# A change to a kernel

A Trainium2 kernel in raw Bass. Each change is traced through the code before it is run; then its result is given, and at the end why.

## The inputs

From the reference program:

~~~python
kernel_name = 'mk_seq_postln_d1_jaxref_r8_41af75'
~~~

The reference program's inputs, by name, type and shape:

~~~text
L0_attn_hidden_states: float32 [8, 512, 128]
L0_attn_W_in: float32 [512, 128]
L0_attn_conv_w: float32 [256, 4]
L0_attn_conv_b: float32 [256]
L0_attn_log_dt: float32 [256]
L0_attn_log_A_real: float32 [256, 8]
L0_attn_A_imag: float32 [256, 8]
L0_attn_C_re: float32 [256, 8]
L0_attn_C_im: float32 [256, 8]
L0_attn_D: float32 [256]
L0_attn_W_out: float32 [128, 256]
L0_ffn_gate_w: float32 [8, 128]
L0_ffn_gate_b: float32 [8]
L0_ffn_expert_bias: float32 [8]
L0_ffn_w1: float32 [8, 128, 512]
L0_ffn_b1: float32 [8, 512]
L0_ffn_w2: float32 [8, 512, 128]
L0_ffn_b2: float32 [8, 128]
~~~

## The kernel

This version passes the check below. Parts that the changes do not touch are left out, as marked.

~~~python
import math
from contextlib import ExitStack
import numpy as np
import concourse.bass as bass
from concourse import mybir
F32 = mybir.dt.float32
I32 = mybir.dt.int32
U32 = mybir.dt.uint32
ALU = mybir.AluOpType
ACT = mybir.ActivationFunctionType
AX = mybir.AxisListType
P = 128
BATCH, SEQ, DM = 8, 512, 128
CHAN, STATES, TAPS = 256, 8, 4
EXPERTS, DFF = 8, 512
TOKENS = BATCH * SEQ
CHUNK = P
CHUNKS = SEQ // CHUNK
TILES = TOKENS // P
PAIRS = TILES // 2
GH = 8
STRIPS, STRIP = 4, 32
PAIR = GH // STRIPS
GROUPS = CHAN // GH
LAGS = CHUNKS - 1
SCOLS = LAGS * BATCH
KLEN = CHUNK + 1
KROW = 2 * CHUNK
BLOCKS = TILES + EXPERTS - 1
# ... lines 30 to 35 left out
KINDS = EXPERTS + 1
# ... lines 37 to 48 left out
MAGIC = float(1.5 * 2 ** 23)
TWO_PI = 6.2831850
QUARTER = float(math.pi / 2)
# ... lines 52 to 63 stand in the diff
ROWS_RING, OUT_RING, STAGE_RING, DEEP = 12, 8, 4, 4
X1_RING = 8
assert EARLY_BLOCKS == ROWS_RING and BLOCKS == 3 * ROWS_RING + 3
def wait_past(engine, semaphore, count):
    if not isinstance(count, int) or count > 0:
        engine.wait_ge(semaphore, count)
def wait_apart(engine, semaphore, count):
# ... lines 71 to 77 stand in the diff
    toeplitz = bass.AP(kext.tensor, 0, [[1, P], [KROW, CHAN], [1, CHUNK]])
# ... lines 79 to 81 left out
    with ctx:
        def sb(name, shape, dt=F32):
            return ctx.enter_context(nc.sbuf_tensor(name, shape, dt))
        def sem(name):
            return ctx.enter_context(nc.semaphore(name))
        banks = ctx.enter_context(nc.psum_tensor("banks", [P, 8 * 512], F32))
        bank = [banks[:, i * 512:(i + 1) * 512] for i in range(8)]
        def backwards(i, at, count):
            return bass.AP(banks[:, :].tensor, i * 512 + at, [[8 * 512, P], [CHUNK, count], [-1, CHUNK]])
        X = sb("X", [P, CHAN, TILES])
        Z = sb("Z", [P, CHAN, TILES])
        BR = sb("BR", [P, 3 * 4096])
        CR = sb("CR", [P, GROUPS * KLEN])
        TR = sb("TR", [P, T_SLOTS * GH * CHUNK])
        RE = sb("RE", [P, 4096 + 3840])
# ... lines 97 to 106 stand in the diff
        XT = sb("XT", [P, A_BATCH, XPAD + SEQ])
        Win = sb("Win", [P, 2 * CHAN])
        Wx = sb("Wx", [P, TAPS, CHAN])
        cbias = sb("cbias", [P, CHAN])
        BC = Wx[:, :, :].rearrange("p t c -> p (t c)").rearrange("p (k m c) -> p k m c", k=2, m=4)
        V = Win[:, 0:2 * GH * SCOLS].rearrange("p (k h c) -> p k h c", k=2, h=GH)
        empties = TR[:, 1024:1024 + FILL_ROWS * ROW]
        cw_row = TR[0:1, 5120:5120 + TAPS * CHAN]
        one_row = TR[0:1, 6144:6144 + P]
        prm = EN[:, 2816:2976].rearrange("p (i g) -> p i g", i=5)
        sm = EN[:, 2048:2816].rearrange("p (i g) -> p i g", i=24)
# ... lines 118 to 130 stand in the diff
        ones = EN[:, 2048:2176]
        w_out_d = cbias[:, :]
        centre = sb("centre", [P, DM + EXPERTS])
# ... lines 134 to 140 stand in the diff
        empty_block = RW[:, 2304:2304 + ROW]
# ... lines 142 to 151 left out
        def late(at, shape, dt=F32):
# ... lines 153 to 160 left out
        back = EN[:, 2608:2608 + KINDS]
        base = EN[:, 2624:2624 + KINDS]
# ... lines 163 to 182 left out
        WS = stage_home[:, 0:STAGE_RING * DFF].rearrange("p (s c) -> p s c", s=STAGE_RING)
        HT = stage_home[:, 2048:2048 + DEEP * DFF].rearrange("p (s c) -> p s c", s=DEEP)
        XsT = stage_home[:, 4096:4096 + DEEP * P].rearrange("p (s c) -> p s c", s=DEEP)
        est = stage_home[:, 4608:4608 + DEEP * 6].rearrange("p (s c) -> p s c", s=DEEP)
# ... lines 187 to 194 stand in the diff
        s_late = sem("late_weights_loaded")
        s_xt = [sem(f"batch_loaded{k}") for k in range(A_BATCH)]
        s_pad = sem("padding_zeroed")
# ... lines 198 to 204 left out
        s_cwb = sem("conv_weights_broadcast")
        s_cb = sem("conv_bias_loaded")
        s_wx = sem("conv_weights_ready")
        s_const = sem("constants_ready")
# ... lines 209 to 214 left out
        s_dec = sem("decay_rates_ready")
        s_rat = sem("ratio_ready")
        s_atan = sem("arctan_ready")
# ... lines 218 to 238 stand in the diff
        s_yt = sem("product_copied")
# ... lines 240 to 242 left out
        s_z = sem("z_ready")
        s_bt = sem("state_turns_ready")
        s_bw = sem("state_turns_step")
        s_bs = sem("state_sines_ready")
# ... lines 247 to 252 left out
        s_yc = sem("mixer_output_copied")
# ... lines 254 to 317 left out
        def stage_weights(queue, n, e):
            wait_past(queue, s_up, n - (STAGE_RING - 1))
            queue.dma_start(WS[:, n % STAGE_RING, :], w1.rearrange("e d f -> (e d) f")[bass.ds(e * P, P), :])\
                 .then_inc(s_ws[n % STAGE_RING], 16)
# ... lines 322 to 332 stand in the diff
            sp.dma_start(dskip[:, :], d_skip).then_inc(s_late, 16)
            sp.dma_start(gwT[:, :], gate_w_t).then_inc(s_late, 16)
            sp.dma_start(gbias[:, 0, :], gate_b.to_broadcast([P, EXPERTS])).then_inc(s_late, 16)
            sp.dma_start(gbias[:, 1, :], expert_bias.to_broadcast([P, EXPERTS])).then_inc(s_late, 16)
            sp.wait_ge(s_dec, 2)
            sp.dma_start(rows_dram[0, :].rearrange("(n g) -> n g", g=GROUPS), sm[:, AR, :]).then_inc(s_rows, 16)
            sp.dma_start(rows_dram[1, :].rearrange("(n g) -> n g", g=GROUPS), sm[:, TURNS, :]).then_inc(s_rows, 16)
# ... lines 340 to 346 left out
            rows_of = slots_dram.rearrange("(p n) c -> p (n c)", p=P).rearrange("p (t q) -> p t q", t=FILL_TURNS)
# ... lines 348 to 354 stand in the diff
                filled += turns
            sp.wait_ge(s_kx, 3)
            sp.dma_start(kext.rearrange("(j p) c -> p j c", p=P), Kx[:, :, :]).then_inc(s_kd, 16)
            sp.wait_ge(s_kd, 16)
            sp.wait_ge(s_fill, 16 * len(FILLS))
            def load_toeplitz(r, k):
                group = r * T_SLOTS + k
# ... lines 362 to 370 stand in the diff
                    load_toeplitz(r, k)
            sp.wait_ge(s_y, GROUPS + 1)
            sp.dma_start(B1, b1).then_inc(s_b1, 16)
            sp.dma_start(W2.rearrange("p e q -> p (e q)"), w2).then_inc(s_ew, 16)
            sp.dma_start(B2.rearrange("p e d -> p (e d)"), b2.to_broadcast([P, EXPERTS * DM])).then_inc(s_ew, 16)
# ... lines 376 to 379 left out
            def load_slots(n, row):
                slot, turn = n % ROWS_RING, n // ROWS_RING
# ... lines 382 to 396 left out
            for g in range(4, BLOCKS, 4):
# ... lines 398 to 402 left out
                rows = table_values(sp, first_row, g, last_row)
# ... lines 404 to 408 left out
                sp.wait_ge(s_out[k], 16 * ((BLOCKS - 1 - k) // OUT_RING + 1))
# ... lines 410 to 416 stand in the diff
            nc.gpsimd.memset(YT[:, 1, 64:], 0.0).then_inc(s_yt0, 1)
# ... lines 418 to 437 left out
            def group_tables(r, k):
# ... lines 439 to 441 left out
                falls = decay.rearrange("p m (s n g) -> p (m s) n g", s=STRIPS, g=GROUPS)[:, :, :, one].rearrange("p m n g -> p m (n g)")
                nc.gpsimd.tensor_tensor(
# ... lines 444 to 450 stand in the diff
                pairs = view.rearrange("p (q r) -> p r q", r=2)
                for r, at, step in ((0, first_up, step_up), (1, first_down, step_down)):
                    nc.gpsimd.iota(pairs[:, r, :], [[step, EXPERTS // 2]], base=at, channel_multiplier=0,
                                   allow_small_or_imprecise_dtypes=True)
# ... lines 455 to 461 left out
            for r, step in ((0, P), (1, -P)):
                nc.gpsimd.iota(row_steps[:, :, 0:EXPERTS].rearrange("p b (q r) -> p r b q", r=2)[:, r, :, :],
# ... lines 464 to 470 stand in the diff
                group_tables(0, k)
            with pool.Fori(1, GROUPS // 2) as r:
# ... lines 473 to 525 left out
        def _(act):
# ... lines 527 to 530 left out
            nc.scalar.activation(sm[:, DT, :], prm[:, LOG_DT, :], ACT.Exp).then_inc(s_yt, LEAD)
            nc.scalar.activation(sm[:, EA, :], prm[:, LOG_A, :], ACT.Exp).then_inc(s_exp1, 1)
            act.wait_ge(s_dec, 1)
# ... lines 534 to 608 stand in the diff
                nc.scalar.activation(BC[:, k, LAGS, :], Ctab[:, bass.ds(g, 1), 1:KLEN].rearrange("p g j -> p (g j)"),
                                     ACT.Copy).then_inc(s_cc, 1)
# ... lines 611 to 621 stand in the diff
                part = Z[:, bass.ds(r * 2 * GH, 2 * GH), :].rearrange("p c t -> p (c t)")
                nc.scalar.activation(part, part, ACT.Silu).then_inc(s_zs, 1)
# ... lines 624 to 709 left out
        def _(dve):
            steps = [0]
            def done(instruction):
                steps[0] += 1
                instruction.then_inc(s_vstep, 1)
                dve.wait_ge(s_vstep, steps[0])
            tt = nc.vector.tensor_tensor
            ts = nc.vector.tensor_scalar
            stt = nc.vector.scalar_tensor_tensor
# ... lines 719 to 726 left out
            nc.vector.tensor_copy(v(TURNS), v(AI)).then_inc(s_dec, 2)
            done(ts(smt[:, 1, :], v(AI), 0.5, None, ALU.mult))
# ... lines 729 to 746 stand in the diff
                    row = turns_row[:, half * 1024:half * 1024 + 1024].rearrange("p (s q) -> p s q", s=2)
                    part = Btab[:, LAG_ORDER[i] - 1, half * 2:half * 2 + 2, :, :, :].rearrange("p s r n g -> p s r (n g)")
                    cosine, sine = part[:, :, 0, :], part[:, :, 1, :]
                    if step:
                        dve.wait_ge(s_bw, i * 6 + ((step - 1) * 2 + half + 1))
                    if step == 0:
# ... lines 753 to 762 stand in the diff
            done(ts(phase[:, :], phase[:, :], 0.25, 0.25, ALU.mult, ALU.add))
# ... lines 764 to 776 left out
            done(tt(v(T1), v(T1), v(T2), ALU.subtract))
# ... lines 778 to 783 stand in the diff
# ... lines 784 to 794 left out
            ts(v(T3), v(T1), 1.0, None, ALU.add).then_inc(s_rat, 1)
# ... lines 796 to 798 left out
# ... lines 799 to 805 stand in the diff
                done(ts(v(T2), v(PHI), -2.0, about, ALU.mult, ALU.add))
# ... lines 807 to 814 left out
            dve.wait_ge(s_const, 1)
            ts(v(PHI), v(PHI), phase[:, :], None, ALU.add).then_inc(s_phi, 1)
# ... lines 817 to 819 left out
# ... lines 820 to 866 stand in the diff
            for j in range(2):
                nc.vector.tensor_copy(Kx[:, j:j + 1, 0:CHUNK], backwards(j, CHUNK - 1, 1))\
# ... lines 869 to 881 stand in the diff
                wait_past(dve, s_y, g)
                shape = [P, STRIPS, PAIR, SCOLS]
                stt(V[:, k, :, :].rearrange("p (s h) c -> p s h c", s=STRIPS),
                    bank[6 + k][:, 0:PAIR * SCOLS].rearrange("p (h c) -> p h c", h=PAIR).unsqueeze(1).to_broadcast(shape),
                    sm[:, AMP, bass.ds(g, 1)],
                    mask8[:, :].rearrange("p (s h) -> p s h", s=STRIPS).unsqueeze(3).to_broadcast(shape), ALU.mult, ALU.mult)\
# ... lines 888 to 899 stand in the diff
            tt(gbias[:, 2, :], gbias[:, 0, :], gbias[:, 1, :], ALU.add).then_inc(s_ctr, 1)
# ... lines 901 to 1079 left out
                        experts = table_values(dve, bexp, new + 1, EXPERTS - 1)
# ... lines 1081 to 1137 stand in the diff
                xg = XG[:, k % 2, :, :]
                out_s = s[:, 0:PAIR * SCOLS].rearrange("p (h c) -> p h c", h=PAIR)
                pe.wait_ge(s_xg, g + 1)
                pe.wait_ge(s_bc, g + 1)
                pe.wait_ge(s_v, g + (LEAD - 1))
                for lag in range(LAGS):
                    cols = SCOLS - lag * BATCH
                    for strip in range(STRIPS):
                        at = slice(strip * STRIP, (strip + 1) * STRIP)
                        last = mm(out_s[at, :, lag * BATCH:], BC[:, k % 2, lag, at],
                                  xg[:, strip * PAIR:(strip + 1) * PAIR, 0:cols], start=(lag == 0), stop=(lag == LAGS - 1))
                last.then_inc(s_s, 1)
            def convolve(r, k):
# ... lines 1151 to 1156 left out
                for h in range(GH):
                    at, part = h // 4 * P, h % 4 * TILES
                    last = mm(yt[part:part + TILES, at:at + P], xg[:, h, :], Tring[:, k, h, :], start=True, stop=True)
                last.then_inc(s_tm, 1)
            def finish(r, k):
# ... lines 1162 to 1164 left out
                pe.wait_ge(s_yc, g + (LEAD - 1))
# ... lines 1166 to 1168 left out
                pe.wait_ge(s_v, g + (LEAD + 1))
# ... lines 1170 to 1185 stand in the diff
            finish(GROUPS // T_SLOTS - 1, T_SLOTS - 1)
            pe.wait_ge(s_gw, 1)
            pe.wait_ge(s_wo, 16)
            for j in range(2):
                last = mm(bank[3][:, j * (DM + EXPERTS):(j + 1) * (DM + EXPERTS)], w_out_d[:, j * P:j * P + P], centre[:, :],
# ... lines 1191 to 1288 left out
            up(tail, 2)
# ... lines 1290 to 1296 stand in the diff
    import concourse.bacc as _bacc
# ... lines 1298 to 1300 left out
    def by_group(x):
        return x.reshape((GH, GROUPS) + x.shape[1:]).swapaxes(0, 1).reshape(x.shape)
    def by_state(x):
        x = x.reshape(STRIPS, PAIR, GROUPS, STATES).transpose(0, 1, 3, 2).reshape(STRIPS, 1, PAIR * STATES, GROUPS)
        return _np.concatenate([x, x], axis=1).reshape(P, GROUPS)
    hidden = a["L0_attn_hidden_states"]
    w_in = a["L0_attn_W_in"]
    laid = {
        "hidden_t": hidden.transpose(2, 0, 1),
# ... lines 1310 to 1315 stand in the diff
        "d_skip": by_group(a["L0_attn_D"]).reshape(2, P).T,
# ... lines 1317 to 1330 left out
        args.append(nc.dram_tensor(name, x.shape, _mybir.dt.from_np(x.dtype), kind="ExternalInput").ap())
# ... lines 1332 to 1335 left out
~~~

## The check

Each version is built for the chip and then run in the instruction-level simulator with its race detector on. The run must end, and the outputs must be finite and agree with the reference within bounds. A version can fail by a data race, a semaphore race, a deadlock, NaN or inf, wrong values, a read of memory that it has not written, or a refusal by the build. The simulator fills memory that was never written with NaN and refuses most reads of bytes that still belong to an earlier tile.

## Change 1, to the kernel above

~~~diff
--- before.py
+++ after.py
@@ -52,12 +52,13 @@
 TURN = float(1.0 / (2.0 * math.pi))
 T_SLOTS = 8
 LAG_ORDER = (3, 1, 2)
-X_BANKS, Z_BANKS = (4, 5, 0, 1), (2, 3, 6, 7)
+X_BANKS, Z_BANKS, CHANNEL_BANKS, TURN_BANKS = (4, 5), (2, 3), (0, 1), (6, 7)
+BY_TIME, BY_CHANNEL = (0, 2, 4, 6), (1, 3, 5, 7)
+STRIDE, STEPS = 16, CHUNK // 16 + 1
+C_COLS = STEPS + STRIDE
 LEAD = 3
 A_BATCH = 4
 XPAD = TAPS - 1
-FIRST = 2 * GH
-EARLY = 14
 UP_BANKS, SLOT_BANKS, DOWN_BANKS = (0, 1, 4, 5), (2, 3), (6, 7)
 AHEAD = 2
 HT_LEAD, F1_LEAD = 3, 2
@@ -71,7 +72,7 @@
     if not isinstance(count, int) or count > 0:
         engine.wait_ge(semaphore, count)
         engine.nop(nofuse=True)
-def build(nc, hidden_t, w_in_t, conv_w, conv_b, states, d_skip, w_out, gate_w_t,
+def build(nc, hidden_t, w_in_t, conv_w, conv_b, conv_columns, states, d_skip, w_out, gate_w_t,
           gate_b, expert_bias, w1, b1, w2, b2, out):
     kext = nc.dram_tensor("kernel_rows", [CHAN, KROW], F32).ap()
     rows_dram = nc.dram_tensor("decay_and_turns", [2, P * GROUPS], F32).ap()
@@ -97,10 +98,14 @@
         RW, EN = RE[:, 0:4096], RE[:, 4096:]
         Btab = BR[:, :].rearrange("p (m s r n g) -> p m s r n g", m=3, s=STRIPS, r=2, g=GROUPS)
         Ctab = CR[:, :].rearrange("p (g j) -> p g j", g=GROUPS)
-        turnsC = BR[:, 0:GROUPS * KLEN].rearrange("p (g j) -> p g j", g=GROUPS)
-        wholeC = BR[:, GROUPS * KLEN:GROUPS * KLEN + 16 * KLEN].rearrange("p (g j) -> p g j", g=16)
+        C_SIZE = GROUPS * C_COLS
+        decayC = BR[:, 4096:4096 + C_SIZE].rearrange("p (g i) -> p g i", g=GROUPS)
+        wavesC = BR[:, 4096 + C_SIZE:4096 + 3 * C_SIZE].rearrange("p (q g i) -> p q g i", q=2, g=GROUPS)
+        sineC, cosineC = wavesC[:, 0, :, :], wavesC[:, 1, :, :]
         Tring = TR[:, :].rearrange("p (s h u) -> p s h u", s=T_SLOTS, h=GH)
         Sel = TR[:, 0:1024].rearrange("p (g c) -> p g c", g=GROUPS)
+        partC = [TR[:, at:at + 1024].rearrange("p (g a b) -> p g a b", g=GROUPS // 4, b=STRIDE) for at in (1984, 3008)]
+        convolved = TR[:, 6144:8192].rearrange("p (s j u) -> p s j u", s=2, j=2)
         decay_row = RW[:, 0:2048]
         turns_row = RW[:, 2048:4096]
         decay = RE[:, 0:3 * 2048].rearrange("p (m c) -> p m c", m=LAGS)
@@ -118,13 +123,14 @@
         smt = EN[:, 3584:3584 + 2 * GROUPS].rearrange("p (i g) -> p i g", i=2)
         quarter = sb("quarter", [P, 1])
         tau = sb("tau", [P, LAGS])
-        jrow = EN[:, 2976:2976 + KLEN]
+        jrow = EN[:, 2976:2976 + C_COLS]
         phase = sb("phase", [P, 1])
         epscol = sb("epscol", [P, 1])
         mask16 = sb("mask16", [P, 2 * GH])
         mask8 = sb("mask8", [P, GH])
         Kx = TR[:, 4096:4096 + 2 * KROW].rearrange("p (j c) -> p j c", j=2)
         dskip = sb("dskip", [P, 2])
+        columns = sb("columns", [P, 2, TAPS + 1])
         ident = sb("ident", [P, P])
         LATE = 2048 + 384
         before = Win[:, 2 * GH * SCOLS:]
@@ -134,7 +140,7 @@
         Wo = Wx[:, :, :].rearrange("p t c -> p (t c)")[:, 0:2 * (DM + EXPERTS)].rearrange("p (j c) -> p j c", j=2)
         gwT = sb("gwT", [P, EXPERTS])
         gbias = sb("gbias", [P, 3, EXPERTS])
-        XG = EN[:, 2816:3328].rearrange("p (k h t) -> p k h t", k=2, h=GH)
+        XG = EN[:, 2816:3328].rearrange("p (k t h) -> p k h t", k=2, h=GH)
         YT = EN[:, 3328:3840].rearrange("p (k c) -> p k c", k=2)
         GT = RW[:, 0:2048].rearrange("p (s k c) -> p s k c", s=2, k=4)
         square = RW[:, 2048:2048 + DM]
@@ -187,8 +193,12 @@
         emv = stage_home[:, 4640:4640 + DEEP * 2].rearrange("p (s c) -> p s c", s=DEEP)
         esd = stage_home[:, 4648:4648 + DEEP]
         ers = stage_home[:, 4652:4652 + DEEP]
-        x_pairs = X[:, :, :].rearrange("p c (h j b) -> p c h j b", h=2, b=BATCH)
-        z_pairs = Z[:, :, :].rearrange("p c (h j b) -> p c h j b", h=2, b=BATCH)
+        x_groups, z_groups = [home[:, :, :].rearrange("p c t -> p (c t)").rearrange(
+            "p (g q b h) -> p q g b h", g=GROUPS, q=CHUNKS, b=BATCH) for home in (X, Z)]
+        def pair_of(home, batch, half):
+            return home[:, half * 2:half * 2 + 2, :, batch, :]
+        def by_groups(bank):
+            return bank.rearrange("p (j g h) -> p j g h", j=2, h=GH)
         s_params = sem("params_loaded")
         s_win = sem("w_in_loaded")
         s_cw = sem("conv_loaded")
@@ -218,21 +228,30 @@
         s_hyp = sem("hypotenuse_ready")
         s_rows = sem("rows_written")
         s_rowl = sem("rows_broadcast")
+        s_columns = sem("conv_columns_loaded")
+        s_cd = sem("c_products_laid_out")
         s_ce = sem("c_decay_ready")
-        s_cl = sem("c_turns_laid_out")
         s_phi = sem("c_phase_ready")
+        s_cf = sem("c_fraction_step")
         s_ct = sem("c_turns_ready")
         s_cs = sem("c_sines_ready")
+        s_cw2 = sem("c_waves_ready")
+        s_cq = [sem("c_vector_step"), sem("c_pool_step")]
         s_c = sem("c_table_ready")
         s_sel0 = sem("selectors_zeroed")
         s_sel = sem("selectors_ready")
         s_kp = sem("kernel_rows_summed")
         s_kx = sem("kernel_rows_ready")
         s_kd = sem("kernel_rows_stored")
-        s_a = sem("projection_ready")
+        s_zp = sem("gates_projected")
+        s_xp = sem("x_projected_by_time")
+        s_xc = sem("x_projected_by_channel")
+        s_last_tap = sem("last_tap_ready")
+        s_tap = sem("tap_added")
+        s_cv = sem("convolved_by_channel")
+        s_xtr = sem("convolved_transposed")
+        s_te = sem("convolved_kept")
         s_xb = sem("x_biased")
-        s_xfirst = sem("first_channels_biased")
-        s_zlast = sem("last_gates_projected")
         s_silu = sem("silu_table_loaded")
         s_xg = sem("group_input_ready")
         s_tm = sem("toeplitz_multiplied")
@@ -322,11 +341,28 @@
         def load_batch(queue, b):
             slot = b % A_BATCH
             queue.dma_start(XT[:, slot, XPAD:], hidden_t[:, b, :]).then_inc(s_xt[slot], 16)
+        def c_table(engine, maths, quarter):
+            which = quarter // 2
+            step, turn = s_cq[which], quarter % 2
+            part = slice(quarter * (GROUPS // 4), (quarter + 1) * (GROUPS // 4))
+            shape = [P, GROUPS // 4, STEPS - 1, STRIDE]
+            table = Ctab[:, part, 0:CHUNK].rearrange("p g (a b) -> p g a b", b=STRIDE)
+            other = partC[which]
+            def at_step(wave):
+                return wave[:, part, 0:STEPS - 1].unsqueeze(3).to_broadcast(shape)
+            def in_step(wave):
+                return wave[:, part, STEPS:].unsqueeze(2).to_broadcast(shape)
+            maths.tensor_tensor(other, at_step(cosineC), in_step(sineC), ALU.mult).then_inc(step, 1)
+            maths.tensor_tensor(table, at_step(sineC), in_step(cosineC), ALU.mult).then_inc(step, 1)
+            maths.tensor_copy(Ctab[:, part, CHUNK], sineC[:, part, STEPS - 1])
+            engine.wait_ge(step, turn * 2 + 2)
+            maths.tensor_tensor(table, table, other, ALU.add).then_inc(s_c, 1)
         block = ctx.enter_context(nc.Block(no_gpsimd_drain=True))
         @block.sync
         def _(sp):
             sp.dma_start(prm[:, :, :], states).then_inc(s_params, 16)
             sp.dma_start(cw_row[:, :], conv_w.rearrange("t c -> (t c)").unsqueeze(0)).then_inc(s_cw, 16)
+            sp.dma_start(columns[:, :, :], conv_columns).then_inc(s_columns, 16)
             for b in range(2, A_BATCH):
                 load_batch(sp, b)
             sp.dma_start(cbias[:, :], conv_b.to_broadcast([P, CHAN])).then_inc(s_cb, 16)
@@ -348,7 +384,10 @@
             filled = 0
             for b in range(A_BATCH, BATCH):
                 turns = FILLS[b - A_BATCH]
-                sp.wait_ge(s_a, (b - A_BATCH) * 2 + 2)
+                old = b - A_BATCH
+                if old in BY_TIME:
+                    sp.wait_ge(s_xp, BY_TIME.index(old) * 2 + 2)
+                sp.wait_ge(s_zp, old * 2 + 2)
                 load_batch(sp, b)
                 sp.dma_start(rows_of[:, filled:filled + turns, :],
                              empties.unsqueeze(1).to_broadcast([P, turns, FILL_ROWS * ROW])).then_inc(s_fill, 16)
@@ -362,9 +401,12 @@
                 if not isinstance(r, int):
                     sp.wait_ge(s_tm, group - (T_SLOTS - 1))
                 sp.dma_start(Tring[:, k, :, :], toeplitz[:, bass.ds(group * GH, GH), :]).then_inc(s_t[k], 16)
-            for k in range(T_SLOTS):
+            for k in range(T_SLOTS - 2):
                 load_toeplitz(0, k)
-            sp.wait_ge(s_xb, PAIRS)
+            sp.wait_ge(s_xtr, len(BY_CHANNEL) * 2)
+            for k in range(T_SLOTS - 2, T_SLOTS):
+                load_toeplitz(0, k)
+            sp.wait_ge(s_xb, len(BY_TIME) * 2)
             sp.dma_start(w_out_d, w_out).then_inc(s_wo, 16)
             with sp.Fori(1, GROUPS // T_SLOTS) as r:
                 for k in range(T_SLOTS):
@@ -410,7 +452,9 @@
         @block.gpsimd
         def _(pool):
             nc.gpsimd.memset(XT[:, :, 0:XPAD], 0.0).then_inc(s_pad, 1)
-            nc.gpsimd.iota(jrow[:, :], [[1, KLEN]], base=0, channel_multiplier=0, allow_small_or_imprecise_dtypes=True)
+            nc.gpsimd.iota(jrow[:, 0:STEPS], [[STRIDE, STEPS]], base=0, channel_multiplier=0,
+                           allow_small_or_imprecise_dtypes=True)
+            nc.gpsimd.iota(jrow[:, STEPS:], [[1, STRIDE]], base=0, channel_multiplier=0, allow_small_or_imprecise_dtypes=True)
             nc.gpsimd.iota(tau[:, :], [[CHUNK, LAGS]], base=CHUNK - 1, channel_multiplier=-1,
                            allow_small_or_imprecise_dtypes=True)\
               .then_inc(s_pad, 1)
@@ -444,7 +488,20 @@
                     BC[:, k, 0:LAGS, :].rearrange("p m (s r n) -> p (m s) r n", s=STRIPS, r=2),
                     Btab[:, :, :, :, :, one].rearrange("p m s r n g -> p (m s) r (n g)"),
                     falls.unsqueeze(2).to_broadcast([P, LAGS * STRIPS, 2, PAIR * STATES]), ALU.mult).then_inc(s_bc, 1)
-            pool.wait_ge(s_c, 2)
+            pool.wait_ge(s_dec, 2)
+            pool.wait_ge(s_pad, 2)
+            for i, table in ((AR, decayC), (TURNS, sineC)):
+                nc.gpsimd.tensor_tensor(table, jrow.unsqueeze(1).to_broadcast([P, GROUPS, C_COLS]),
+                                        sm[:, i, :].unsqueeze(2).to_broadcast([P, GROUPS, C_COLS]), ALU.mult).then_inc(s_cd, 1)
+            def c_waves():
+                pool.wait_ge(s_ce, 1)
+                pool.wait_ge(s_cs, 2)
+                nc.gpsimd.tensor_tensor(wavesC, wavesC, decayC.unsqueeze(1).to_broadcast([P, 2, GROUPS, C_COLS]), ALU.mult)\
+                  .then_inc(s_cw2, 1)
+                pool.wait_ge(s_cw2, 1)
+            c_waves()
+            c_table(pool, nc.gpsimd, 2)
+            c_table(pool, nc.gpsimd, 3)
             nc.gpsimd.memset(ones, 1.0)
             nc.gpsimd.iota(erow, [[-1, EXPERTS]], base=EXPERTS, channel_multiplier=0, allow_small_or_imprecise_dtypes=True)
             def up_or_down(view, first_up, step_up, first_down, step_down):
@@ -464,7 +521,7 @@
                                [[step, BLOCKS + 1], [0, EXPERTS // 2]], base=0, channel_multiplier=0,
                                allow_small_or_imprecise_dtypes=True)
             nc.gpsimd.iota(brow, [[1, BLOCKS + 1]], base=0, channel_multiplier=0, allow_small_or_imprecise_dtypes=True)
-            pool.wait_ge(s_a, PAIRS)
+            pool.wait_ge(s_xp, len(BY_TIME) * 2)
             pool.wait_ge(s_bs, LAGS * 2)
             pool.wait_ge(s_be, LAGS)
             for k in range(2):
@@ -534,75 +591,84 @@
             nc.scalar.activation(sm[:, TH, :], sm[:, AR, :], ACT.Tanh, scale=0.5).then_inc(s_tanh, 1)
             act.wait_ge(s_ang, 1)
             nc.scalar.activation(smt[:, :, :], smt[:, :, :], ACT.Sin, scale=TWO_PI).then_inc(s_sin1, 1)
-            def c_decay(groups):
-                for g in groups:
-                    last = nc.scalar.activation(Ctab[:, g, :], jrow[:, :], ACT.Exp, scale=sm[:, AR, g:g + 1])
-                last.then_inc(s_ce, 1)
+            def last_tap(i):
+                for j in range(2):
+                    act.wait_ge(s_xc, i * 2 + (j + 1))
+                    wait_past(act, s_xtr, (i - 1) * 2)
+                    nc.scalar.activation(convolved[:, i % 2, j, :], bank[CHANNEL_BANKS[j]], ACT.Identity,
+                                         scale=columns[:, j, TAPS - 1:TAPS], bias=columns[:, j, TAPS:]).then_inc(s_last_tap, 1)
+            def keep_convolved(i):
+                for half in range(2):
+                    act.wait_ge(s_xtr, i * 2 + (half + 1))
+                    nc.scalar.activation(pair_of(x_groups, BY_CHANNEL[i], half), by_groups(bank[TURN_BANKS[half]]), ACT.Copy)\
+                      .then_inc(s_te, 1)
+            def keep_z(batch, half):
+                n = batch * 2 + half
+                act.wait_ge(s_zp, n + 1)
+                nc.scalar.activation(pair_of(z_groups, batch, half), by_groups(bank[Z_BANKS[half]]), ACT.Copy).then_inc(s_z, 1)
+            def state_sines(i):
+                sines, cosines = [Btab[:, LAG_ORDER[i] - 1, :, q, :, :].rearrange("p s n g -> p s (n g)") for q in (1, 0)]
+                act.wait_ge(s_bw, i * 6 + 6)
+                nc.scalar.activation(cosines, sines, ACT.Abs).then_inc(s_bt, 1)
+                nc.scalar.activation(sines, sines, ACT.Sin, scale=TWO_PI).then_inc(s_bs, 1)
+                act.wait_ge(s_bt, i + 1)
+                nc.scalar.activation(cosines, cosines, ACT.Sin, scale=-TWO_PI, bias=quarter[:, :]).then_inc(s_bs, 1)
             act.wait_ge(s_pad, 2)
-            c_decay(range(EARLY))
+            act.wait_ge(s_columns, 16)
+            last_tap(0)
+            keep_z(0, 0)
+            keep_z(0, 1)
             act.wait_ge(s_rat, 1)
             nc.scalar.activation(sm[:, PHI, :], sm[:, RAT, :], ACT.Arctan).then_inc(s_atan, 1)
             nc.scalar.activation(sm[:, T4, :], sm[:, T3, :], ACT.Sqrt).then_inc(s_hyp, 1)
-            def keep_z(i, k):
-                n = i * 4 + k
-                if n == PAIRS - 1:
-                    act.wait_ge(s_zlast, 1)
-                else:
-                    act.wait_ge(s_a, n + 1)
-                nc.scalar.activation(z_pairs[:, :, k % 2, :, bass.ds(i * 2 + k // 2, 1)].rearrange("p c j b -> p j (c b)"),
-                                     bank[Z_BANKS[k]][:, :].rearrange("p (j c) -> p j c", j=2), ACT.Copy).then_inc(s_z, 1)
-            def state_sines(i):
-                for q, scale, bias in ((1, TWO_PI, 0.0), (0, -TWO_PI, quarter[:, :])):
-                    rows = Btab[:, LAG_ORDER[i] - 1, :, q, :, :].rearrange("p s n g -> p s (n g)")
-                    act.wait_ge(s_bt, i * 2 + 2)
-                    nc.scalar.activation(rows, rows, ACT.Sin, scale=scale, bias=bias).then_inc(s_bs, 1)
             def state_decay(lag):
                 nc.scalar.activation(decay[:, lag, :], decay_row, ACT.Exp, scale=tau[:, lag:lag + 1]).then_inc(s_be, 1)
-            def c_sines(half):
-                part = turnsC[:, half * 16:half * 16 + 16, :].rearrange("p g j -> p (g j)")
-                act.wait_ge(s_ct, half + 1)
-                nc.scalar.activation(part, part, ACT.Sin, scale=TWO_PI).then_inc(s_cs, 1)
-            def c_turns(half):
-                act.wait_ge(s_phi, 1)
-                for g in range(half * 16, half * 16 + 16):
-                    last = nc.scalar.activation(turnsC[:, g, :], jrow[:, :], ACT.Identity, scale=sm[:, TURNS, g:g + 1],
-                                                bias=sm[:, PHI, g:g + 1])
-                last.then_inc(s_cl, 1)
-            keep_z(0, 0)
+            def c_decay():
+                act.wait_ge(s_cd, 2)
+                nc.scalar.activation(decayC, decayC, ACT.Exp).then_inc(s_ce, 1)
+            def c_sines():
+                act.wait_ge(s_cf, 3)
+                nc.scalar.activation(cosineC, sineC, ACT.Abs).then_inc(s_ct, 1)
+                nc.scalar.activation(sineC, sineC, ACT.Sin, scale=TWO_PI).then_inc(s_cs, 1)
+                act.wait_ge(s_ct, 1)
+                nc.scalar.activation(cosineC, cosineC, ACT.Sin, scale=-TWO_PI, bias=quarter[:, :]).then_inc(s_cs, 1)
+            keep_z(1, 0)
+            keep_z(1, 1)
+            c_decay()
             act.wait_ge(s_rowl, 32)
             state_decay(2)
-            c_turns(0)
-            keep_z(0, 1)
-            c_turns(1)
-            keep_z(0, 2)
-            keep_z(0, 3)
-            c_decay(range(EARLY, GROUPS))
-            keep_z(1, 0)
             act.wait_ge(s_const, 3)
-            c_sines(0)
-            keep_z(1, 1)
-            c_sines(1)
-            keep_z(1, 2)
+            c_sines()
+            last_tap(1)
+            keep_convolved(0)
             state_sines(0)
-            keep_z(1, 3)
             keep_z(2, 0)
             keep_z(2, 1)
+            keep_z(3, 0)
+            keep_z(3, 1)
+            last_tap(2)
+            keep_convolved(1)
             state_sines(1)
-            keep_z(2, 2)
-            keep_z(2, 3)
-            keep_z(3, 0)
+            keep_z(4, 0)
+            keep_z(4, 1)
+            keep_z(5, 0)
+            keep_z(5, 1)
+            last_tap(3)
+            keep_convolved(2)
+            keep_z(6, 0)
+            keep_z(6, 1)
             state_sines(2)
-            keep_z(3, 1)
             act.wait_ge(s_bw, LAGS * 6)
             for lag in (1, 0):
                 state_decay(lag)
             nc.scalar.activation(ssq[:, 0, 0:1], epscol[:, :], ACT.Silu).then_inc(s_silu, 1)
             nc.scalar.activation(ssq[:, 1, 0:1], epscol[:, :], ACT.Copy).then_inc(s_cc, LEAD)
-            keep_z(3, 2)
+            keep_convolved(3)
             def group_input(r, k):
                 g = r * 2 + k
                 wait_past(act, s_s, g - 1)
-                nc.scalar.activation(XG[:, k, :, :], X[:, bass.ds(g * GH, GH), :], ACT.Silu).then_inc(s_xg, 1)
+                nc.scalar.activation(EN[:, 2816 + k * 256:3072 + k * 256],
+                                     X[:, bass.ds(g * GH, GH), :].rearrange("p h t -> p (h t)"), ACT.Silu).then_inc(s_xg, 1)
             def group_product(r, k):
                 g = r * 2 + k
                 wait_past(act, s_y, g)
@@ -611,11 +677,12 @@
                 act.wait_ge(s_tm, g + 1)
                 later_first = backwards(k, CHUNK - 1, 2)
                 nc.scalar.activation(YT[:, k, :].rearrange("p (j u) -> p j u", j=2), later_first, ACT.Copy).then_inc(s_yt, 1)
-            act.wait_ge(s_xfirst, 1)
+            act.wait_ge(s_xb, len(BY_TIME) * 2)
+            act.wait_ge(s_te, len(BY_CHANNEL) * 2)
             group_input(0, 0)
-            keep_z(3, 3)
-            act.wait_ge(s_xb, PAIRS)
+            keep_z(7, 0)
             group_input(0, 1)
+            keep_z(7, 1)
             act.wait_ge(s_silu, 1)
             act.wait_ge(s_z, PAIRS)
             def gate_silu(r):
@@ -729,18 +796,27 @@
             done(nc.vector.tensor_copy(smt[:, 0, :], v(AI)))
             done(ts(sm[:, T1:T1 + 2, :], smt[:, :, :], MAGIC, MAGIC, ALU.add, ALU.subtract))
             tt(smt[:, :, :], smt[:, :, :], sm[:, T1:T1 + 2, :], ALU.subtract).then_inc(s_ang, 1)
-            dve.wait_ge(s_win, 16)
-            dve.wait_ge(s_cwb, 2)
-            for j in range(2):
-                tt(Wx[:, j * 2:j * 2 + 2, :], Win[:, 0:CHAN].unsqueeze(1).to_broadcast([P, 2, CHAN]),
-                   bank[6 + j][:, :].rearrange("p (t c) -> p t c", t=2), ALU.mult).then_inc(s_wx, 1)
-            def bias(i, k):
-                n = i * 4 + k
-                dve.wait_ge(s_a, n + 1)
-                b = bass.ds(i * 2 + k // 2, 1)
-                tt(x_pairs[:, :, k % 2, :, b].rearrange("p c j b -> p j (c b)"),
-                   bank[X_BANKS[k]][:, :].rearrange("p (j c) -> p j c", j=2),
-                   cbias[:, :].unsqueeze(1).to_broadcast([P, 2, CHAN]), ALU.add).then_inc(s_xb, 1)
+            def conv_weights():
+                dve.wait_ge(s_win, 16)
+                dve.wait_ge(s_cwb, 2)
+                for j in range(2):
+                    tt(Wx[:, j * 2:j * 2 + 2, :], Win[:, 0:CHAN].unsqueeze(1).to_broadcast([P, 2, CHAN]),
+                       bank[6 + j][:, :].rearrange("p (t c) -> p t c", t=2), ALU.mult).then_inc(s_wx, 1)
+            def bias(batch, half):
+                dve.wait_ge(s_xp, BY_TIME.index(batch) * 2 + (half + 1))
+                tt(pair_of(x_groups, batch, half), by_groups(bank[X_BANKS[half]]),
+                   cbias[:, :].rearrange("p (g h) -> p g h", h=GH).unsqueeze(1).to_broadcast([P, 2, GROUPS, GH]), ALU.add)\
+                  .then_inc(s_xb, 1)
+            def earlier_taps(i):
+                for back in range(1, TAPS):
+                    for j in range(2):
+                        if back == 1:
+                            dve.wait_ge(s_last_tap, i * 2 + (j + 1))
+                        else:
+                            dve.wait_ge(s_tap, i * 4 + (back - 2) * 2 + (j + 1))
+                        sums = convolved[:, i % 2, j, back:]
+                        stt(sums, bank[CHANNEL_BANKS[j]][:, 0:SEQ - back], columns[:, j, TAPS - 1 - back:TAPS - back], sums,
+                            ALU.mult, ALU.add).then_inc(s_cv if back == TAPS - 1 else s_tap, 1)
             def state_turns(i, step):
                 lag = tau[:, LAG_ORDER[i] - 1:LAG_ORDER[i]]
                 for half in range(2):
@@ -753,10 +829,8 @@
                         ts(cosine, row, lag, MAGIC, ALU.mult, ALU.add).then_inc(s_bw, 1)
                     elif step == 1:
                         ts(cosine, cosine, MAGIC, None, ALU.subtract).then_inc(s_bw, 1)
-                    elif step == 2:
+                    else:
                         stt(sine, row, lag, cosine, ALU.mult, ALU.subtract).then_inc(s_bw, 1)
-                    else:
-                        stt(cosine, sine, -1.0, sine, ALU.mult, ALU.max).then_inc(s_bt, 1)
             dve.wait_ge(s_cb, 16)
             dve.wait_ge(s_const, 1)
             done(nc.vector.tensor_reduce(phase[:, :], mask16[:, GH:2 * GH], AX.X, ALU.add))
@@ -778,6 +852,7 @@
             done(tt(v(T2), prm[:, C_RE, :], v(WI), ALU.mult))
             done(tt(v(T3), prm[:, C_IM, :], v(WR), ALU.mult))
             done(tt(v(T2), v(T2), v(T3), ALU.add))
+            conv_weights()
             done(tt(v(T3), v(T2), prm[:, A_IM, :], ALU.mult))
             done(tt(v(PP), v(T1), v(EA), ALU.mult))
             done(tt(v(PP), v(T3), v(PP), ALU.subtract))
@@ -799,7 +874,6 @@
             done(tt(v(T1), v(T1), v(T2), ALU.add))
             done(nc.vector.reciprocal(v(DEN), v(T1)))
             done(stt(v(DEN), v(DEN), 2.0, v(MX), ALU.mult, ALU.mult))
-            bias(0, 0)
             dve.wait_ge(s_atan, 1)
             done(ts(v(PHI), v(PHI), TURN, None, ALU.mult))
             def reflect(condition, about):
@@ -820,47 +894,37 @@
             at = bass.AP(TR[:, :].tensor, 0, [[T_SLOTS * GH * CHUNK, P], [4 * 32, GROUPS // 4], [32 + GH, 4], [1, GH]])
             tt(at, v(AMP).rearrange("p (a b) -> p a b", b=4).unsqueeze(3).to_broadcast([P, GROUPS // 4, 4, GH]),
                mask16[:, 0:GH].unsqueeze(1).unsqueeze(1).to_broadcast([P, GROUPS // 4, 4, GH]), ALU.mult).then_inc(s_sel, 1)
-            def c_fraction(half):
-                dve.wait_ge(s_cl, half + 1)
-                wait_past(dve, s_ct, half)
-                part, whole = turnsC[:, half * 16:half * 16 + 16, :], wholeC
-                done(ts(whole, part, MAGIC, MAGIC, ALU.add, ALU.subtract))
-                tt(part, part, whole, ALU.subtract).then_inc(s_ct, 1)
-            def c_table(half):
-                part = slice(half * 16, half * 16 + 16)
-                dve.wait_ge(s_ce, 2)
-                dve.wait_ge(s_cs, half + 1)
-                tt(Ctab[:, part, :], Ctab[:, part, :], turnsC[:, part, :], ALU.mult).then_inc(s_c, 1)
+            dve.wait_ge(s_phi, 1)
+            dve.wait_ge(s_cd, 2)
+            tt(sineC[:, :, 0:STEPS], sineC[:, :, 0:STEPS], v(PHI).unsqueeze(2).to_broadcast([P, GROUPS, STEPS]), ALU.add)\
+              .then_inc(s_cf, 1)
+            dve.wait_ge(s_cf, 1)
+            ts(cosineC, sineC, MAGIC, MAGIC, ALU.add, ALU.subtract).then_inc(s_cf, 1)
+            dve.wait_ge(s_cf, 2)
+            tt(sineC, sineC, cosineC, ALU.subtract).then_inc(s_cf, 1)
+            dve.wait_ge(s_columns, 16)
+            earlier_taps(0)
+            bias(0, 0)
+            bias(0, 1)
             dve.wait_ge(s_rowl, 32)
-            state_turns(0, 0)
-            state_turns(0, 1)
-            bias(0, 1)
-            bias(0, 2)
-            state_turns(0, 2)
-            c_fraction(0)
-            bias(0, 3)
-            bias(1, 0)
-            state_turns(0, 3)
-            c_fraction(1)
-            bias(1, 1)
-            bias(1, 2)
-            c_table(0)
-            bias(1, 3)
-            c_table(1)
-            dve.wait_ge(s_c, 2)
-            state_turns(1, 0)
-            state_turns(1, 1)
+            for step in range(3):
+                state_turns(0, step)
             bias(2, 0)
-            state_turns(1, 2)
+            earlier_taps(1)
+            for step in range(3):
+                state_turns(1, step)
             bias(2, 1)
-            state_turns(1, 3)
-            bias(2, 2)
-            state_turns(2, 0)
-            state_turns(2, 1)
-            bias(2, 3)
-            state_turns(2, 2)
-            state_turns(2, 3)
-            bias(3, 0)
+            dve.wait_ge(s_cw2, 1)
+            c_table(dve, nc.vector, 0)
+            c_table(dve, nc.vector, 1)
+            bias(4, 0)
+            earlier_taps(2)
+            bias(4, 1)
+            dve.wait_ge(s_c, 4)
+            for step in range(3):
+                state_turns(2, step)
+            bias(6, 0)
+            earlier_taps(3)
             dve.wait_ge(s_const, 2)
             dve.wait_ge(s_late, 64)
             dve.wait_ge(s_kp, 1)
@@ -869,13 +933,7 @@
                   .then_inc(s_kx, 1)
             dve.wait_ge(s_kx, 2)
             tt(Kx[:, :, CHUNK - 1], Kx[:, :, CHUNK - 1], dskip[:, :], ALU.add).then_inc(s_kx, 1)
-            for k in range(1, 3):
-                bias(3, k)
-            dve.wait_ge(s_a, PAIRS)
-            for at, signal in ((slice(0, FIRST), s_xfirst), (slice(FIRST, CHAN), s_xb)):
-                tt(x_pairs[:, at, 1, :, BATCH - 1:].rearrange("p c j b -> p j (c b)"),
-                   bank[X_BANKS[3]][:, :].rearrange("p (j c) -> p j c", j=2)[:, :, at],
-                   cbias[:, at].unsqueeze(1).to_broadcast([P, 2, at.stop - at.start]), ALU.add).then_inc(signal, 1)
+            bias(6, 1)
             def states(r, k):
                 g = r * 2 + k
                 dve.wait_ge(s_s, g + 1)
@@ -888,12 +946,12 @@
                     .then_inc(s_v, 1)
             def output(r, k):
                 g = r * 2 + k
-                group = X[:, bass.ds(g * GH, GH), :].rearrange("p h t -> p (h t)")
-                gates = Z[:, bass.ds(g * GH, GH), :].rearrange("p h t -> p (h t)")
+                group = X[:, bass.ds(g * GH, GH), :]
+                gates = Z[:, bass.ds(g * GH, GH), :].rearrange("p h t -> p (h t)").rearrange("p (t h) -> p h t", h=GH)
                 dve.wait_ge(s_zs, r + 1)
                 dve.wait_ge(s_y, g + 2)
-                tt(group, bank[4 + k][:, 0:GH * TILES], gates, ALU.mult).then_inc(s_yc, 1)
-            dve.wait_ge(s_a, PAIRS)
+                tt(group, bank[4 + k][:, 0:GH * TILES].rearrange("p (h t) -> p h t", h=GH), gates, ALU.mult).then_inc(s_yc, 1)
+            dve.wait_ge(s_zp, PAIRS)
             dve.wait_ge(s_const, 3)
             dve.wait_ge(s_late, 64)
             ts(centre[:, 0:DM], ident[:, :], 1.0 / DM, None, ALU.subtract).then_inc(s_ctr, 1)
@@ -1081,57 +1139,88 @@
         @block.tensor
         def _(pe):
             mm = nc.tensor.matmul
-            def project(i, k):
-                n = i * 4 + k
-                batch = i * 2 + k // 2
-                slot = batch % A_BATCH
-                pe.wait_ge(s_xt[slot], (batch // A_BATCH + 1) * 16)
-                wait_past(pe, s_xb, n - 3)
-                wait_past(pe, s_z, n - 3)
-                if i == 3 and k >= 2:
-                    pe.wait_ge(s_kx, k - 1)
-                def project_x(j):
-                    chunk = k % 2 * 2 + j
+            def loaded(batch):
+                pe.wait_ge(s_xt[batch % A_BATCH], (batch // A_BATCH + 1) * 16)
+            def project_gates(batch):
+                loaded(batch)
+                for half in range(2):
+                    wait_past(pe, s_z, batch * 2 + (half - 1))
+                    for j in range(2):
+                        at = XPAD + (half * 2 + j) * CHUNK
+                        last = mm(bank[Z_BANKS[half]][:, j * CHAN:(j + 1) * CHAN], XT[:, batch % A_BATCH, at:at + CHUNK],
+                                  Win[:, CHAN:], start=True, stop=True)
+                    last.then_inc(s_zp, 1)
+            def project_by_time(batch, half):
+                loaded(batch)
+                wait_past(pe, s_xb, BY_TIME.index(batch) * 2 + (half - 1))
+                for j in range(2):
                     for tap in range(TAPS):
-                        at = chunk * CHUNK + tap
-                        last = mm(bank[X_BANKS[k]][:, j * CHAN:(j + 1) * CHAN], XT[:, slot, at:at + CHUNK], Wx[:, tap, :],
-                                  start=(tap == 0), stop=(tap == TAPS - 1))
-                    return last
-                def project_z(j):
-                    at = XPAD + (k % 2 * 2 + j) * CHUNK
-                    return mm(bank[Z_BANKS[k]][:, j * CHAN:(j + 1) * CHAN], XT[:, slot, at:at + CHUNK], Win[:, CHAN:],
-                              start=True, stop=True)
-                if n < PAIRS - 1:
+                        at = (half * 2 + j) * CHUNK + tap
+                        last = mm(bank[X_BANKS[half]][:, j * CHAN:(j + 1) * CHAN], XT[:, batch % A_BATCH, at:at + CHUNK],
+                                  Wx[:, tap, :], start=(tap == 0), stop=(tap == TAPS - 1))
+                last.then_inc(s_xp, 1)
+            def project_by_channel(i):
+                batch = BY_CHANNEL[i]
+                loaded(batch)
+                for j in range(2):
+                    wait_past(pe, s_cv, i * 2 + (j - 1))
+                    mm(bank[CHANNEL_BANKS[j]][:, :], Win[:, j * P:j * P + P], XT[:, batch % A_BATCH, XPAD:], start=True, stop=True)\
+                        .then_inc(s_xc, 1)
+            def transpose_convolved(i):
+                pe.wait_ge(s_cv, i * 2 + 2)
+                for half in range(2):
+                    wait_past(pe, s_te, i * 2 + (half - 1))
                     for j in range(2):
-                        project_x(j)
-                        last = project_z(j)
-                    last.then_inc(s_a, 1)
-                else:
-                    project_x(0)
-                    project_x(1).then_inc(s_a, 1)
-                    project_z(0)
-                    project_z(1).then_inc(s_zlast, 1)
+                        for c in range(2):
+                            at, chunk = j * CHAN + c * P, half * 2 + j
+                            last = nc.tensor.transpose(bank[TURN_BANKS[half]][:, at:at + P],
+                                                       convolved[:, i % 2, c, chunk * CHUNK:chunk * CHUNK + CHUNK], ident[:, :])
+                    last.then_inc(s_xtr, 1)
+            def sum_kernel_rows():
+                pe.wait_ge(s_te, 6)
+                pe.wait_ge(s_sel, 1)
+                pe.wait_ge(s_c, 4)
+                for q in range(4):
+                    for strip in range(4):
+                        for half in range(2):
+                            g = half * 16 + strip * 4 + q
+                            last = mm(bank[6 + half][strip * 32:strip * 32 + 32, 0:CHUNK], Sel[:, g, :], Ctab[:, g, 0:CHUNK],
+                                      start=(q == 0), stop=(q == 3))
+                last.then_inc(s_kp, 1)
+            pe.wait_ge(s_win, 16)
+            project_by_channel(0)
+            project_gates(0)
             pe.wait_ge(s_one, 1)
             pe.wait_ge(s_cw, 16)
             for j in range(2):
                 mm(bank[6 + j][:, :], one_row[:, :], cw_row[:, j * 512:j * 512 + 512], start=True, stop=True).then_inc(s_cwb, 1)
+            project_gates(1)
             pe.wait_ge(s_wx, 2)
             pe.wait_ge(s_pad, 1)
-            steps = [(i, k) for i in range(4) for k in range(4)]
-            for i, k in steps[:13]:
-                project(i, k)
-            pe.wait_ge(s_xb, 12)
-            pe.wait_ge(s_sel, 1)
-            pe.wait_ge(s_c, 2)
-            for q in range(4):
-                for strip in range(4):
-                    for half in range(2):
-                        g = half * 16 + strip * 4 + q
-                        last = mm(bank[half][strip * 32:strip * 32 + 32, 0:CHUNK], Sel[:, g, :], Ctab[:, g, 0:CHUNK],
-                                  start=(q == 0), stop=(q == 3))
-            last.then_inc(s_kp, 1)
-            for i, k in steps[13:]:
-                project(i, k)
+            project_by_time(0, 0)
+            project_by_time(0, 1)
+            project_by_time(2, 0)
+            project_by_channel(1)
+            pe.wait_ge(s_const, 3)
+            transpose_convolved(0)
+            project_by_time(2, 1)
+            project_gates(2)
+            project_gates(3)
+            project_by_time(4, 0)
+            project_by_channel(2)
+            transpose_convolved(1)
+            project_by_time(4, 1)
+            project_gates(4)
+            project_gates(5)
+            project_by_channel(3)
+            project_by_time(6, 0)
+            transpose_convolved(2)
+            project_gates(6)
+            sum_kernel_rows()
+            project_by_time(6, 1)
+            pe.wait_ge(s_kx, 2)
+            transpose_convolved(3)
+            project_gates(7)
             def sum_states(r, k):
                 g = r * T_SLOTS + k
                 s = bank[6 + k % 2]
@@ -1170,16 +1259,15 @@
                 pe.wait_ge(s_cc, g + (LEAD + 1))
                 mm(y[:, 0:GH * TILES].rearrange("p (h t) -> p h t", h=GH)[:, :, BATCH:], BC[:, slot, LAGS, :],
                    V[:, slot, :, :], start=False, stop=True).then_inc(s_y, 1)
-            pe.wait_ge(s_xb, PAIRS - 1)
-            pe.wait_ge(s_z, PAIRS - 1)
-            pe.wait_ge(s_kx, 2)
-            pe.wait_ge(s_const, 3)
+            pe.wait_ge(s_xb, len(BY_TIME) * 2)
+            pe.wait_ge(s_te, len(BY_CHANNEL) * 2)
             pe.wait_ge(s_yt0, 1)
             with pe.Fori(0, GROUPS // T_SLOTS) as r:
                 for k in range(T_SLOTS):
                     convolve(r, k)
                     sum_states(r, k)
                     finish(r, k - 1)
+            pe.wait_ge(s_z, PAIRS)
             pe.wait_ge(s_ctr, 2)
             pe.wait_ge(s_late, 64)
             mm(bank[2][:, 0:EXPERTS], centre[:, 0:DM], gwT[:, :], start=True, stop=True).then_inc(s_gwp, 1)
@@ -1290,7 +1378,7 @@
             experts = table_values(pe, bexp, BLOCKS - 3, EXPERTS - 1)
             for m in range(3):
                 down(tail, m, experts)
-_ORDER = ("hidden_t", "w_in_t", "conv_w", "conv_b", "states", "d_skip",
+_ORDER = ("hidden_t", "w_in_t", "conv_w", "conv_b", "conv_columns", "states", "d_skip",
           "w_out", "gate_w_t", "gate_b", "expert_bias", "w1", "b1", "w2", "b2")
 def kernel(**inputs):
     import numpy as _np
@@ -1310,6 +1398,8 @@
         "w_in_t": _np.concatenate([by_group(w_in[:CHAN]), by_group(w_in[CHAN:])]).T,
         "conv_w": by_group(a["L0_attn_conv_w"]).T,
         "conv_b": by_group(a["L0_attn_conv_b"])[None],
+        "conv_columns": _np.concatenate([by_group(a["L0_attn_conv_w"]), by_group(a["L0_attn_conv_b"])[:, None]], axis=1)
+                           .reshape(2, P, TAPS + 1).transpose(1, 0, 2),
         "states": _np.stack([by_state(x) for x in (
             _np.broadcast_to(a["L0_attn_log_dt"][:, None], (CHAN, STATES)), a["L0_attn_log_A_real"],
             a["L0_attn_A_imag"], a["L0_attn_C_re"], a["L0_attn_C_im"])], axis=1),
~~~

### Trace

1. Hunks in order.
 - Constants: CHANNEL_BANKS (0, 1), TURN_BANKS (6, 7), STEPS 9, C_COLS 25. `build` gains `conv_columns`.
 - Views: `decayC`/`wavesC` in BR, `partC` and `convolved` in TR, `jrow` of 25 columns, new tile `columns`, `XG` relaid, X/Z relaid by group.
 - Semaphores: s_a, s_cl, s_xfirst and s_zlast go; s_zp, s_xp, s_xc, s_last_tap, s_tap, s_cv, s_xtr, s_te and the c_* ones come.
 - `c_table` is shared by Vector and Pool.
 - SP: columns load, refill waits, Toeplitz slots 6 and 7 held back.
 - Pool: products, `c_waves`, two quarters. ACT: last taps, copies, sines. DVE: earlier taps, biases, `conv_weights` moved. PE: new order, transposes, `sum_kernel_rows` on banks 6 and 7.
 - `_ORDER` and host layout.

2. BR. C_SIZE = 32*25 = 800, so `decayC` is 4096..4895 and `wavesC` 4896..6495. Both lie in Btab m=1 (4096..8191). LAG_ORDER (3, 1, 2) makes `state_turns(0)` write m=2, (1) write m=0 and (2) write m=1. Before the last stands `dve.wait_ge(s_c, 4)`, and s_c gets one increment per quarter. That line closes the overlap.

3. `c_table` counts. Quarters 0 and 1 use s_cq[0], waiting 2 then 4; quarters 2 and 3 use s_cq[1] likewise. Each semaphore is raised by one engine only. Quarter 1 rewrites `partC[0]` after quarter 0's add has read it, on the same in-order engine. That is a write after a read; the Trainium skill's pages on Vector ordering measure the read-after-write hazard, not this one. It remains a small uncertainty, as does ACT's in-place `Sin` on `sineC` after `Abs` read it.

4. Channel banks. `project_by_channel(1)`: j=0 waits s_cv >= 1, j=1 waits >= 2. s_cv rises at back == 3, per j. `earlier_taps(0)` waits s_last_tap 1 and 2, then s_tap 1, 2 and 3, 4. For i=3: s_last_tap 7 and 8, s_tap 13..16. ACT's read of the bank precedes s_last_tap, which precedes s_cv. Closed by `wait_past(pe, s_cv, i * 2 + (j - 1))`.

5. Progress. PE `project_gates(1)` needs s_z 1, given by `keep_z(0, 0)` after `last_tap(0)`, which needs only s_xc 2, already issued. PE `project_by_channel(1)` needs `earlier_taps(0)`, after `s_atan` and s_cd. ACT `c_sines` needs s_cf 3, from DVE before its taps. `transpose_convolved(0)` has negative or zero s_te waits. `bias(2, 1)` needs s_xp 4, issued after that transpose. `last_tap(2)` wants s_xtr 2. No cycle appears in the printed order.

6. XT refills. Batch 5 waits s_zp >= 4. Batch 1's channel projection is issued on PE before `project_gates(1)`, and matmuls complete in program order by the Trainium skill's TensorE page. Batch 4 also waits s_xp >= 2, batch 6 waits s_xp >= 4. Closed.

7. TR. `convolved = TR[:, 6144:8192]` with s=2, j=2, u=512, so `convolved[:, 0, 0, :]` is 6144..6655 on all partitions. The unchanged line `one_row = TR[0:1, 6144:6144 + P]` is 6144..6271 on partition 0. The bytes overlap. Who touches them, and in what order?
 - PE: `project_by_channel(0)` (s_xc 1, 2), `project_gates(0)`, `pe.wait_ge(s_one, 1)`, then `mm(bank[6 + j][:, :], one_row[:, :], cw_row...)`, raising s_cwb.
 - ACT: `act.wait_ge(s_pad, 2)`, `act.wait_ge(s_columns, 16)`, then `last_tap(0)` with `act.wait_ge(s_xc, i * 2 + (j + 1))`, that is s_xc >= 1, and the write of 6144..6655.
 s_xc 1 is raised by a matmul issued before the `one_row` matmuls, so it cannot say that they have finished.

8. Could an earlier ACT wait imply s_cwb? ACT waits on s_dec and s_ang before this, both from DVE. DVE's wait `dve.wait_ge(s_cwb, 2)` used to stand just after s_ang; it now sits in `conv_weights()`, called later still. Neither s_dec nor s_ang follows it. s_pad is from Pool and s_columns from a DMA. A few early ACT lines are left out; nothing printed orders the `one_row` matmuls before ACT's write, nor that write after them. PE waits on nothing from ACT before the `one_row` matmuls in the printed lines. This is an unordered write against a read in SBUF. If ACT comes first, the broadcast weights are also corrupt.

9. Other TR tenants. `cw_row` 5120..6143 stays clear of `convolved`. Kx is 4096..4607, `partC` 1984..4031, Sel 0..1023. Toeplitz slots 6 and 7 are 6144..8191 and wait on `sp.wait_ge(s_xtr, len(BY_CHANNEL) * 2)`, s_xtr 8, after the last transposes read `convolved`. The extent of `empties` depends on unprinted constants.

10. Kernel rows. `sum_kernel_rows` writes `bank[6 + half]` and raises s_kp. DVE, after `dve.wait_ge(s_kp, 1)`, runs the unchanged `nc.vector.tensor_copy(Kx[:, j:j + 1, 0:CHUNK], backwards(j, CHUNK - 1, 1))`. `backwards(i, ...)` starts at `i * 512 + at`, so j = 0, 1 reads banks 0 and 1. These last received `project_by_channel(3)`, batch 7's projection. Is the line altered by the diff? The hunk before it ends at the s_kp wait, and the next one begins at `.then_inc(s_kx, 1)`; the line stays. The Toeplitz rows then hold projected inputs, not kernel sums. The read is ordered after the bank's writer through s_last_tap, so it is finite and no race, but the mixer output is wrong on every schedule.

11. Remaining places. `sum_kernel_rows` waits s_te >= 6, so banks 6 and 7 are free; `transpose_convolved(3)` follows `pe.wait_ge(s_kx, 2)`. That wait fits a reader of banks 6 and 7 that does not exist. `jrow` (2976..3000) dies before XG is written, behind s_xb and s_te. `output` indexes gates as (t h), matching the new Z layout.

12. Two faults. Wrong Kx bank: certain, but seen only when outputs are compared. The unordered `one_row`/`convolved` pair: met near the start of the run, where the race detector is on. On the printed waits the race should stop the run first; should a hidden wait cover it, wrong values would follow. The forecast is a data race on TR 6144..6271.

Verdict before the run: it fails with a data race (chance of passing: 3 in 100).

### Result

The version failed with a data race.

~~~text
RaceCondition: Single-core race (core 0)
WRITE(TR) without proper synchronization with prior op READ(TR) which is PE instruction #8, but this WRITE is only synchronized with PE instructions through #1.
Prior Instruction I-3967 :  PE Matmult out=[dt.float32@banks_set+3584:[[4096, 128], [1, 512]]] in=[dt.float32@TR_set+5632:[[8192, 1], [1, 512]], dt.float32@TR_set+6144:[[8192, 1], [1, 128]]] start_tensor_calc=True stop_tensor_calc=True tile_size=(32, 128) tile_position=(0, 0)  update:S[conv_weights_broadcast]++1
Current Instruction I-1509 : ACT Activation wait:S[x_projected_by_channel]>=1 out=[dt.float32@TR_set+6144:[[8192, 128], [1, 512]]] in=[dt.float32@banks_set:[[4096, 128], [1, 512]], dt.float32@columns_set+4:[[10, 128], [1, 1]], dt.float32@columns_set+3:[[10, 128], [1, 1]], 0] func=ActivationFunctionType.Identity  update:S[last_tap_ready]++1
~~~

## Trying a fix

Steps 7 and 8 found it: ACT I-1509 writes TR from 6144 after s_xc >= 1, PE #1, while Matmult I-3967, PE #8, reads `one_row` there. ACT must wait for both s_cwb increments. Step 10's stale `backwards(j, ...)` must read banks 6 and 7 too.

~~~diff
--- before.py
+++ after.py
@@ -616,4 +616,5 @@
             act.wait_ge(s_pad, 2)
             act.wait_ge(s_columns, 16)
+            act.wait_ge(s_cwb, 2)
             last_tap(0)
             keep_z(0, 0)
@@ -930,5 +931,5 @@
             dve.wait_ge(s_kp, 1)
             for j in range(2):
-                nc.vector.tensor_copy(Kx[:, j:j + 1, 0:CHUNK], backwards(j, CHUNK - 1, 1))\
+                nc.vector.tensor_copy(Kx[:, j:j + 1, 0:CHUNK], backwards(6 + j, CHUNK - 1, 1))\
                   .then_inc(s_kx, 1)
             dve.wait_ge(s_kx, 2)
~~~

Both `one_row` matmuls raise s_cwb, so the wait for 2 puts every write of `convolved` after them. PE reaches them before its first wait on s_z, so no cycle appears, unless the left-out source of s_one needs ACT later. The Kx copy now reads the banks that `sum_kernel_rows` fills, held until s_kx 2. The remaining risk is a third fault in left-out lines or in the relaid views, hidden by the early stop. Chance of passing: 82 in 100.

The patched version failed with a data race.

~~~text
RaceCondition: Single-core race (core 0)
WRITE(TR) without proper synchronization with prior op READ(TR) which is Pool instruction #29, but this WRITE is only synchronized with Pool instructions through #27.
Prior Instruction I-977 :  PL TensorTensor wait:S[c_pool_step]>=2 out=[dt.float32@CR_set+2064:[[4128, 128], [129, 8], [1, 128]]] in=[dt.float32@CR_set+2064:[[4128, 128], [129, 8], [1, 128]], dt.float32@TR_set+3008:[[8192, 128], [1, 1024]]] op=AluOpType.add  update:S[c_table_ready]++1
Current Instruction I-978 :  PL TensorTensor out=[dt.float32@TR_set+3008:[[8192, 128], [1, 1024]]] in=[dt.float32@BR_set+6296:[[12288, 128], [25, 8], [1, 8], [0, 16]], dt.float32@BR_set+5505:[[12288, 128], [25, 8], [0, 8], [1, 16]]] op=AluOpType.mult  update:S[c_pool_step]++1
~~~

### A second try, on top of the first

The first fault is gone; the run now reaches a second one that it hid, which step 3 left as a small uncertainty. Pool quarter 2's add I-977, #29, reads `partC[1]` at TR 3008..4031. Quarter 3's first multiply I-978 writes the same columns with no wait; the last Pool wait, for s_cq[1] >= 2, covers only through #27. By the Trainium skill's GPSIMD Engine Reference, completion does not hold back the next Pool instruction. A repair needs the add's completion before that write. A wait for one add on s_c cannot tell whose add counted, as Vector and Pool both raise it. So each add raises its own engine's s_cq, three counts a quarter; both readers wait for 6 on each. The shared helper mends Vector's quarter 1 likewise.

~~~diff
--- before.py
+++ after.py
@@ -353,9 +353,10 @@
             def in_step(wave):
                 return wave[:, part, STEPS:].unsqueeze(2).to_broadcast(shape)
+            wait_past(engine, step, turn * 3)
             maths.tensor_tensor(other, at_step(cosineC), in_step(sineC), ALU.mult).then_inc(step, 1)
             maths.tensor_tensor(table, at_step(sineC), in_step(cosineC), ALU.mult).then_inc(step, 1)
             maths.tensor_copy(Ctab[:, part, CHUNK], sineC[:, part, STEPS - 1])
-            engine.wait_ge(step, turn * 2 + 2)
-            maths.tensor_tensor(table, table, other, ALU.add).then_inc(s_c, 1)
+            engine.wait_ge(step, turn * 3 + 2)
+            maths.tensor_tensor(table, table, other, ALU.add).then_inc(step, 1)
         block = ctx.enter_context(nc.Block(no_gpsimd_drain=True))
         @block.sync
@@ -922,5 +923,6 @@
             earlier_taps(2)
             bias(4, 1)
-            dve.wait_ge(s_c, 4)
+            dve.wait_ge(s_cq[0], 6)
+            dve.wait_ge(s_cq[1], 6)
             for step in range(3):
                 state_turns(2, step)
@@ -1181,5 +1183,6 @@
                 pe.wait_ge(s_te, 6)
                 pe.wait_ge(s_sel, 1)
-                pe.wait_ge(s_c, 4)
+                pe.wait_ge(s_cq[0], 6)
+                pe.wait_ge(s_cq[1], 6)
                 for q in range(4):
                     for strip in range(4):
~~~

Each engine now waits for 3, its own first add, before `partC` is rewritten, and for 5 before the second add; later increments follow these waits. Vector and PE need 6 from both, so all four quarters are finished before BR is reused or `Ctab` is summed. ACT's in-place `Sin` ran before this point without complaint. The risks are a left-out wait on s_c, which would deadlock, and another hidden fault later in the run. Chance of passing: 77 in 100.

The patched version passed the check.

The pass confirms both ordering repairs and the Kx banks together; no run tested a hunk alone, and the patched version was not run on a chip. Completion waits remove both races, and `backwards(6 + j, CHUNK - 1, 1)` mends the Kx banks. One quarter's add must now complete before the next quarter's first multiply starts, on Vector too, where no run showed a need. `s_c` is left declared, with no printed use. Both tries name left-out lines only as a risk.

## Why change 1 failed

The rule for the first race is the Trainium skill's architecture page: engines run in parallel, and unsynchronized access to the same memory is a real hazard. In the passing kernel the next printed tenant of those bytes was a Toeplitz load, issued after `sp.wait_ge(s_kx, 3)`, a chain through later PE work. A chip could multiply `cw_row` by something other than ones (not run).

The second race falls under the check's rule that a Pool write needs the completion of an earlier Pool read of the same bytes. Queue order alone does not count. The passing kernel had no `partC`, and its `c_table` ran on Vector alone. Both Pool instructions cover the same 128 partitions, and the GPSIMD Engine Reference says that a core starts its next share after finishing the last. So a wrong value on a chip is not shown by this message, and for this pair the added wait may do no more than satisfy the check.

The trace in hindsight. The forecast was right, by the true cause. Steps 7 and 8 decided it: overlap at 6144, and s_xc 1 raised before the `one_row` matmuls.

Step 5 is false where `last_tap(0)` "needs only s_xc 2": it also follows `act.wait_ge(s_pad, 2)` and `act.wait_ge(s_columns, 16)`. It also names only s_z 1 for `project_gates(1)`, whose second half needs s_z 2.

Step 10's second fault was in the code. The patched version reads banks 6 and 7 with `backwards(6 + j, CHUNK - 1, 1)`. Wrong values from the old line were not run.

Step 8 rested partly on left-out ACT lines; the first message settles that they hold no ordering. Step 3's doubt about reusing `partC` was settled by the second run for Pool: the detector refuses it. Step 12's "Two faults" was therefore one short. For Vector no run isolates the same reuse.

To carry over. When a change lays a new buffer over an arena such as TR, list every unchanged view on those bytes and, where the old view is used first, check that the new writer is ordered after the old reader's last instruction. A wait on an earlier instruction from the same engine does not give that. In this check it holds on Pool even where reader and writer are both Pool instructions.
